# A change to a kernel

A Trainium2 kernel in raw Bass. Each change is traced through the code before it is run; then its result is given, and at the end why.

## The inputs

From the reference program:

~~~python
kernel_name = 'mk_dlrm_tower_d1_rec_r8_2b36f3'
~~~

The reference program's inputs, by name, type and shape:

~~~text
dense_ctx: float32 [2048, 16]
ids: int32 [2048, 16]
tbl_0: float32 [1250, 256]
tbl_1: float32 [12500, 256]
tbl_2: float32 [1000, 256]
tbl_3: float32 [12500, 256]
tbl_4: float32 [1250, 256]
tbl_5: float32 [1250, 256]
tbl_6: float32 [12500, 256]
tbl_7: float32 [12500, 256]
tbl_8: float32 [1000, 256]
tbl_9: float32 [12500, 256]
tbl_10: float32 [1250, 256]
tbl_11: float32 [12500, 256]
tbl_12: float32 [1250, 256]
tbl_13: float32 [12500, 256]
tbl_14: float32 [1000, 256]
tbl_15: float32 [1000, 256]
W_top1: float32 [64, 512]
b_top1: float32 [512]
W_top2: float32 [512, 256]
b_top2: float32 [256]
W_top3: float32 [256, 1]
L0_rec_Ws: float32 [3, 16, 256]
L0_rec_bs: float32 [3, 16]
~~~

## The kernel

This version passes the check below. Parts that the changes do not touch are left out, as marked.

~~~python
from contextlib import ExitStack
import numpy as np
# ... lines 3 to 9 stand in the diff
ACT = mybir.ActivationFunctionType
AX = mybir.AxisListType
VOCABS = [1250, 12500, 1000, 12500, 1250, 1250, 12500, 12500, 1000, 12500, 1250, 12500, 1250, 12500, 1000, 1000]
P = 128
BATCH = 2048
F = 16
E = 256
EC = E // P
ROWS = P // F
TILES = BATCH // ROWS
PAIR = 2
STEPS = TILES // PAIR
GROUPS = BATCH // P
PER = STEPS // GROUPS
TILES_G = PAIR * PER
BLOCKS = PAIR * EC * ROWS
WRAP = F + F // 2
SHIFTS = F // 2
PAIRS = SHIFTS * F + F // 2
SUM_COLS = PAIR * PAIRS
J = 4
R = P // J
G4 = F // 4
DENSE = 16
HID1, HID2 = 512, 256
H1, H2 = HID1 // P, HID2 // P
EMB_RING = 8
EMB_T_RING = 16
PRODS_RING = 3
# ... lines 39 to 46 stand in the diff
FOLD = (14, 19)
REDUCE = (16, 20)
RELU_ADD = 19
# ... lines 50 to 53 left out
LAST, PREV = GROUPS - 1, GROUPS - 2
ROUND_AT = {PER * g + ROUNDS[k] + q: (k, g, q) for g in range(GROUPS) for k in range(2) for q in range(TURNS)
            if PER * g + ROUNDS[k] + q < STEPS}
END_ROUNDS = [(0, LAST, 0), (1, PREV, 0), (0, LAST, 1), (1, PREV, 1), (1, LAST, 0), (1, LAST, 1)]
ROUND_NO = {of: n for n, of in enumerate([ROUND_AT[s] for s in sorted(ROUND_AT)] + END_ROUNDS)}
SIDE_ORDER = sorted([(PER * g + at, what, g) for g in range(GROUPS) for what, at in
# ... lines 60 to 65 stand in the diff
    return g if rest == 0 and 0 <= g < GROUPS else None
# ... lines 67 to 73 stand in the diff
        def sb(name, shape, dt=FP32):
            return ctx.enter_context(nc.sbuf_tensor(name, shape, dt))
        def ps(name, shape):
            return ctx.enter_context(nc.psum_tensor(name, shape, FP32))
        def sem(name):
            return ctx.enter_context(nc.semaphore(name))
        emb = sb("emb", [P, EMB_RING, PAIR * E])
        emb_t = sb("emb_t", [P, EMB_T_RING, BLOCKS * WRAP])
        prods = sb("prods", [P, PRODS_RING, BLOCKS * PAIRS])
        relu0 = sb("relu0", [P, 2, PAIR, PAIRS - F])
# ... lines 84 to 93 stand in the diff
        w_sb = sb("w_sb", [P, EC, 2, 2 * F])
# ... lines 95 to 110 stand in the diff
        sample_sb = sb("sample_sb", [P, R])
        fold_sb = sb("fold_sb", [P, R])
        h0 = sb("h0", [P, 2, P])
        w1_sb = sb("w1_sb", [2 * CAT, HID1])
        w2_sb = sb("w2_sb", [P, H1, HID2])
        w3_sb = sb("w3_sb", [P, H2])
        b_cols = sb("b_cols", [P, H1 + H2])
        h1 = sb("h1", [P, 2, HID1])
        h2 = sb("h2", [P, 2, HID2])
        y_sb = sb("y_sb", [P, GROUPS])
        turn_ps = ps("turn_ps", [P, 2, PAIR * E])
        sum_ps = ps("sum_ps", [P, 2, 512])
        outer_ps = ps("outer_ps", [P, J, 512])
        SIDE = slice(SUM_COLS + F, SUM_COLS + F + P)
# ... lines 125 to 138 stand in the diff
        emb_t_first = sem("emb_t_first")
        prods_first = sem("prods_first")
        turned = sem("turned")
# ... lines 142 to 150 left out
        z0_taken = sem("z0_taken")
        proj_done = sem("proj_done")
        proj_ready = sem("proj_ready")
        z_wide_ready = [sem(f"z_wide_ready{k}") for k in range(2)]
# ... lines 155 to 160 stand in the diff
        h1_done = sem("h1_done")
        h1_ready = sem("h1_ready")
        h2_done = sem("h2_done")
# ... lines 164 to 168 left out
        zeros_out = sem("zeros_out")
        z_out = sem("z_out")
        z_wide_in = sem("z_wide_in")
# ... lines 172 to 178 stand in the diff
            if earlier:
                kind, n = earlier[-1]
                done, count = {"z0": (z0_taken, n + 1), "z_t": (h0_ready, n + 1), "h2a": (h2_ready, H2 * n + 1),
                               "h2b": (h2_ready, H2 * n + 2), "y": (y_ready, n + 1)}[kind]
                eng.wait_ge(done, count)
        def turned_rows(k):
            if k in (2, 3):
                return outer_ps[:, k - 2, :]
            return turn_ps[:, k % 2, :]
# ... lines 188 to 193 left out
        def multiply(eng, k, b0, b1, own, done):
# ... lines 195 to 197 left out
            every = own.rearrange("p n (u f) -> p n u f", u=1).broadcast_to([P, b1 - b0, SHIFTS - 1, F])
            out = prod_blocks(k)[:, b0:b1, F:SHIFTS * F].rearrange("p n (s f) -> p n s f", f=F)
            eng.tensor_tensor(out, every, shifted, ALU.mult).then_inc(done, 1)
        block = ctx.enter_context(nc.Block())
# ... lines 202 to 219 stand in the diff
            sp.dma_start(b_cols[:, 0:H1], b_cols1).then_inc(top_in, 16)
            sp.dma_start(b_cols[:, H1:], b_cols2).then_inc(top_in, 16)
            sp.wait_ge(zeros_ready, 1)
            for n in range(2):
                sp.dma_start(z_spread_dram[n], z_wide[:, 0, :, :].rearrange("p q n -> p (q n)")).then_inc(zeros_out, 16)
            for g in range(LAST):
                z = z_spread_dram[g % 2]
                sp.wait_ge(zeros_out, 2 * 16)
# ... lines 228 to 234 stand in the diff
                sp.dma_start(z_wide[:, 0, :, :].rearrange("p q n -> p (q n)"), z).then_inc(z_wide_in, 16)
            sp.wait_ge(y_ready, GROUPS - 1)
            sp.dma_start(y_out, y_sb[:]).then_inc(y_stored, 16)
# ... lines 238 to 244 stand in the diff
                if k < STEPS:
                    if t == 0:
                        at_least(pool, turned, k - EMB_RING + 1)
                    rows = rows_sb[:, PAIR * k + t:PAIR * k + t + 1].bitcast(UINT32)
                    nc.gpsimd.indirect_dma_start(
                        out=emb[:, k % EMB_RING, t * E:(t + 1) * E], out_offset=None, in_=tables,
                        in_offset=bass.IndirectOffsetOnAxis(ap=rows, axis=0)).then_inc(
                            gathered_first if (k, t) == (0, 0) else gathered[k % EMB_RING], 16)
            def half_shift(k):
                if k < STEPS:
# ... lines 255 to 259 left out
                    nc.gpsimd.tensor_tensor(prod_blocks(k)[:, :, SHIFTS * F:], x[:, :, 0:SHIFTS], x[:, :, SHIFTS:F],
                                            ALU.mult).then_inc(prods_other[k % PRODS_RING], 1)
# ... lines 262 to 265 left out
            def z0_spread(g):
                pool.wait_ge(z0_ready, g + 1)
                at_least(pool, z0_done, g)
                z = z0_rows[:, g % 2, :].rearrange("p (q j u) -> p j q u", j=J, u=1).broadcast_to([P, J, G4, ROWS])
                m = row_sb[:].rearrange("p (a b r) -> p a b r", a=1, b=1).broadcast_to([P, J, G4, ROWS])
                nc.gpsimd.tensor_tensor(z0_diag[:].rearrange("p (j q r) -> p j q r", j=J, q=G4), z, m,
                                        ALU.mult).then_inc(diag_ready, 1)
            def z_spread(g):
# ... lines 274 to 280 stand in the diff
                                        ALU.mult).then_inc(z_wide_ready[1], 1)
            for k in range(LEAD):
# ... lines 283 to 285 left out
            pool.wait_ge(later_in, N_LATER * 16)
            for slot in range(-1, STEPS):
# ... lines 288 to 291 left out
                if (g := group_at(slot, Z0_DIAG)) is not None:
                    z0_spread(g)
                if (g := group_at(slot, Z_BUILD)) is not None:
                    z_spread(g)
            z_spread(PREV)
        @block.vector
        def _(dve):
            dve.wait_ge(ids_in, 16)
            most, offset = (ids_sb[:, TILES + n:TILES + n + 1].bitcast(FP32) for n in range(2))
            nc.vector.tensor_scalar(rows_sb[:, 0:FIRST_ROWS], ids_sb[:, 0:FIRST_ROWS], 0.0, most, ALU.max, ALU.min).then_inc(setup, 1)
            nc.vector.tensor_scalar(rows_sb[:, FIRST_ROWS:], ids_sb[:, FIRST_ROWS:TILES], 0.0, most, ALU.max, ALU.min).then_inc(setup, 1)
            dve.wait_ge(setup, 1)
# ... lines 304 to 330 stand in the diff
                    first = 0
                    if k == 0:
                        first = BLOCKS // PAIR
                        dve.wait_ge(emb_t_first, 2)
                        multiply(nc.vector, k, 0, first, first_tile().rearrange("p (n f) -> p n f", f=F), prods_first)
                    dve.wait_ge(emb_t_ready, 2 * (k + 1))
                    at_least(dve, sums_done, k - PRODS_RING + 1)
                    multiply(nc.vector, k, first, vector_blocks(k), own[:, first:vector_blocks(k), :], prods_dve)
            def finish0(g):
                dve.wait_ge(relu0_ready, 3 * PER * (g + 1))
                at_least(dve, diag_ready, g - 1)
                nc.vector.tensor_reduce(z0_rows[:, g % 2, :], own0[:, g % 2, :, :], AX.X, ALU.add).then_inc(z0_ready, 1)
            def turn_proj(g):
                dve.wait_ge(proj_done, g + 1)
                if g >= PT_RING:
                    dve.wait_ge(outer_done, ROUND_NO[1, g - PT_RING, TURNS - 1] + 1)
                nc.vector.transpose(proj_b[:, g % PT_RING, :].rearrange("p (f m) -> p f m", f=F),
                                    outer_ps[:, PROJ_BANK, :].rearrange("p (s f) -> p f s", f=F)).then_inc(proj_ready, 1)
            def relu_add(g):
                n = ROUND_NO[1, g, 1]
# ... lines 351 to 364 stand in the diff
                z = z0_rows[:, LAST % 2, :].rearrange("p (q j u) -> p j q u", j=J, u=1).broadcast_to([P, J, G4, ROWS])
                m = row_sb[:].rearrange("p (a b r) -> p a b r", a=1, b=1).broadcast_to([P, J, G4, ROWS])
                nc.vector.tensor_tensor(z0_diag[:].rearrange("p (j q r) -> p j q r", j=J, q=G4), z, m,
                                        ALU.mult).then_inc(diag_ready, 1)
            def z_spread_last(k, z):
                m = sample_sb[:].rearrange("p (q r a) -> p q r a", q=1, a=1)
                nc.vector.tensor_tensor(z_wide[:, k, :, :].rearrange("p q (r a) -> p q r a", a=4),
                                        z.rearrange("p (q u a) -> p q u a", q=G4, u=1).broadcast_to([P, G4, R, 4]),
                                        m.broadcast_to([P, G4, R, 4]), ALU.mult).then_inc(z_wide_ready[k], 1)
# ... lines 374 to 393 stand in the diff
                    finish0(g)
                if (g := group_at(slot, TURN_P)) is not None:
# ... lines 396 to 420 stand in the diff
            nc.vector.tensor_copy(h0[:, LAST % 2, :], sum_ps[:, 0, 0:P]).then_inc(h0_ready, 1)
            relu_hidden1_odd(LAST, sum_ps[:, 1, :])
        @block.scalar
        def _(act):
# ... lines 425 to 431 stand in the diff
                    old = k - EMB_T_RING
                    at_least(act, sums_done, old + 1)
                    at_least(act, proj_done, old // PER + 1)
                    src = turned_rows(k).rearrange("p (n f) -> p n f", f=F)
                    out = emb_blocks(k)
                    half = BLOCKS // PAIR if k == 0 else 0
                    nc.scalar.copy(out[:, half:, 0:F], src[:, half:, :]).then_inc(emb_t_ready, 1)
                    nc.scalar.copy(out[:, half:, F:WRAP], src[:, half:, 0:F // 2]).then_inc(emb_t_ready, 1)
            def take_first_tile():
                act.wait_ge(turned_first, 1)
                src = first_tile().rearrange("p (n f) -> p n f", f=F)
                out = emb_blocks(0)[:, 0:BLOCKS // PAIR, :]
                nc.scalar.copy(out[:, :, 0:F], src).then_inc(emb_t_first, 1)
                nc.scalar.copy(out[:, :, F:WRAP], src[:, :, 0:F // 2]).then_inc(emb_t_first, 1)
# ... lines 446 to 452 left out
            def relu_pairs(k):
                if k < STEPS:
                    g, i = divmod(k, PER)
                    act.wait_ge(sums_done, k + 1)
                    if i == 0:
                        at_least(act, z0_ready, g - 1)
                    for t in range(PAIR):
                        nc.scalar.activation(relu0[:, k % 2, t, :], sum_ps[:, k % 2, t * PAIRS + F:(t + 1) * PAIRS], ACT.Relu,
                                             bias=bias_twice[:, 0:1], scale=2.0,
                                             accum_out=own0[:, g % 2, PAIR * i + t, F:F + 1]).then_inc(relu0_ready, 1)
                    own = sum_ps[:, k % 2, 0:SUM_COLS].rearrange("p (t k) -> p t k", k=PAIRS)[:, :, 0:F]
                    nc.scalar.activation(own0[:, g % 2, PAIR * i:PAIR * (i + 1), 0:F], own, ACT.Relu,
                                         bias=bias_sb[:, 0:1]).then_inc(relu0_ready, 1)
# ... lines 466 to 473 stand in the diff
                nc.scalar.activation(h2[:, g % 2, i * P:(i + 1) * P], src, ACT.Relu,
                                     bias=b_cols[:, H1 + i:H1 + i + 1]).then_inc(h2_ready, 1)
# ... lines 476 to 486 stand in the diff
                    act.wait_ge(y_done, g + 1)
                    nc.scalar.copy(y_sb[:, g:g + 1], sum_ps[:, slot % 2, SUM_COLS + F:SUM_COLS + F + 1]).then_inc(y_ready, 1)
            def relu_hidden1(g):
                act.wait_ge(h1_done, g + 1)
                at_least(act, h2_done, H2 * (g - 1))
                for i in range(H1):
                    src = outer_ps[:, H1_BANK + i % 2, i // 2 * P:(i // 2 + 1) * P]
                    nc.scalar.activation(h1[:, g % 2, i * P:(i + 1) * P], src, ACT.Relu,
                                         bias=b_cols[:, i:i + 1]).then_inc(h1_ready, 1)
            def relu_hidden1_even(g, bank):
                act.wait_ge(h1_done, g + 1)
                act.wait_ge(h2_done, H2 * (g - 1))
                for i in (0, 2):
                    nc.scalar.activation(h1[:, g % 2, i * P:(i + 1) * P], bank[:, i // 2 * P:(i // 2 + 1) * P], ACT.Relu,
                                         bias=b_cols[:, i:i + 1]).then_inc(h1_ready, 1)
# ... lines 502 to 508 stand in the diff
                squares(k)
            for slot in range(STEPS):
                if slot == HIDDEN1 - 2:
                    act.wait_ge(top_in, N_TOP * 16)
                if slot - 1 in ROUND_AT and (ROUND_AT[slot - 1][0], ROUND_AT[slot - 1][2]) != (1, 1):
                    relu_round(*ROUND_AT[slot - 1])
                if (g := group_at(slot - 1, HIDDEN1)) is not None:
# ... lines 516 to 523 left out
                    take_side(slot, *SIDE_AT[slot])
                if slot != 1:
# ... lines 526 to 532 stand in the diff
            relu_half(0, LAST, 1, outer_ps[:, 0:2, :])
            relu_half(1, PREV, 1, turn_ps[:])
            relu_half(1, LAST, 0, outer_ps[:, 0:2, :])
            relu_half(1, LAST, 1, turn_ps[:])
            act.wait_ge(y_done, LAST - 1)
            nc.scalar.copy(y_sb[:, LAST - 2:LAST - 1], outer_ps[:, 2, 0:1]).then_inc(y_ready, 1)
            act.wait_ge(z_t_done, LAST)
            nc.scalar.copy(h0[:, PREV % 2, :], outer_ps[:, 1, 0:P]).then_inc(h0_ready, 1)
            relu_hidden1_even(PREV, outer_ps[:, 2, :])
            relu_hidden1_even(LAST, turn_ps[:, 1, :])
            relu_hidden2(PREV, 0, turn_ps[:, 0, 0:P])
            relu_hidden2(PREV, 1, outer_ps[:, 1, 0:P])
            relu_hidden2(LAST, 0, outer_ps[:, 0, 0:P])
            relu_hidden2(LAST, 1, outer_ps[:, 2, 0:P])
            act.wait_ge(y_done, GROUPS)
            nc.scalar.copy(y_sb[:, PREV:], sum_ps[:, 0, 0:2]).then_inc(y_ready, 1)
        @block.tensor
        def _(pe):
# ... lines 551 to 556 left out
            def turn(k):
                if k < STEPS:
# ... lines 559 to 565 left out
                    for i in range(PAIR * EC):
                        if (k, i) == (0, EC):
                            last.then_inc(turned_first, 1)
# ... lines 569 to 574 left out
                        last = nc.tensor.transpose(out[:, i * P:(i + 1) * P], emb[:, k % EMB_RING, i * P:(i + 1) * P],
                                                   ident_sb[:])
                    last.then_inc(turned, 1)
            def sum_pairs(k):
                if k < STEPS:
# ... lines 580 to 583 left out
                    pe.wait_ge(prods_other[k % PRODS_RING], N_OTHER * (k // PRODS_RING + 1))
                    x = prods[:, k % PRODS_RING, :].rearrange("p (t c r k) -> p c r t k", t=PAIR, c=EC, r=ROWS)
# ... lines 586 to 591 stand in the diff
                                    pe.wait_ge(outer_relu, ROUND_NO[1, g - 1, TURNS - 1] + 1)
                                last = nc.tensor.matmul(sum_ps[s * 2 * F:(s + 1) * 2 * F, k % 2, 0:SUM_COLS], w_sb[:, c, odd, :],
                                                        x[:, c, 2 * s + odd, :, :], start=c == 0 and odd == 0,
                                                        stop=c == EC - 1 and odd == 1)
                    last.then_inc(sums_done, 1)
# ... lines 597 to 603 stand in the diff
                    last = nc.tensor.matmul(out, w2_sb[:, a, i * P:(i + 1) * P], h1[:, g % 2, a * P:(a + 1) * P],
                                            start=a == 0, stop=a == H1 - 1)
                last.then_inc(h2_done, 1)
            def output(g, out):
                pe.wait_ge(h2_ready, H2 * (g + 1))
                for i in range(H2):
                    last = nc.tensor.matmul(out, h2[:, g % 2, i * P:(i + 1) * P], w3_sb[:, i:i + 1], start=i == 0, stop=i == H2 - 1)
                last.then_inc(y_done, 1)
            def side(slot, what, g):
# ... lines 613 to 615 left out
                if what == "z0":
                    pe.wait_ge(diag_ready, g + 1)
                    nc.tensor.matmul(sum_ps[:, slot % 2, SUM_COLS:SUM_COLS + F], z0_diag[:], own_sb[:],
                                     start=True, stop=True).then_inc(z0_done, 1)
                elif what == "z_t":
                    turn_features(g, sum_ps[:, slot % 2, SIDE])
                elif what in ("h2a", "h2b"):
                    pe.wait_ge(h1_ready, H1 * (g + 1))
                    hidden2(g, 0 if what == "h2a" else 1, sum_ps[:, slot % 2, SIDE])
                else:
                    output(g, sum_ps[:, slot % 2, SUM_COLS + F:SUM_COLS + F + 1])
# ... lines 627 to 660 stand in the diff
                                                                         a=2, t=PAIR, c=EC, r=ROWS)
                for c in range(EC):
                    for j in range(J):
                        last = nc.tensor.matmul(outer_ps[j * R:(j + 1) * R, PROJ_BANK, :], wp_sb[:, c, :],
                                                x[:, j // 2, j % 2, c, :, :, 0:F], start=c == 0, stop=c == EC - 1)
# ... lines 666 to 686 stand in the diff
                pe.wait_ge(end_relu_dve, n)
            def hidden1(g, banks):
                pe.wait_ge(h0_ready, g + 1)
                for i in range(H1):
                    rows = slice(i % 2 * CAT, (i % 2 + 1) * CAT)
                    last = nc.tensor.matmul(banks[i % 2][:, i // 2 * P:(i // 2 + 1) * P], w1_sb[rows, i * P:(i + 1) * P],
                                            h0[rows, g % 2, :], start=True, stop=True)
                last.then_inc(h1_done, 1)
# ... lines 695 to 697 left out
            pe.wait_ge(consts_in, N_CONSTS * 16)
            h1_banks = (outer_ps[:, H1_BANK, :], outer_ps[:, H1_BANK + 1, :])
# ... lines 700 to 707 stand in the diff
                    turn(3)
                    pe.wait_ge(prods_first, 1)
# ... lines 710 to 715 left out
                if slot == STEPS - 1:
                    pe.wait_ge(outer_relu, ROUND_NO[0, PREV, 1] + 1)
# ... lines 718 to 720 left out
                if (g := group_at(slot, PROJ)) is not None:
                    project(g)
                for k in range(2):
                    if (g := group_at(slot, FOLD[k])) is not None and (k, g) != (0, PREV):
                        fold(k, g)
                if slot in ROUND_AT:
                    outer_round(*ROUND_AT[slot])
                if (g := group_at(slot, HIDDEN1)) is not None and slot < STEPS - 1:
# ... lines 729 to 736 stand in the diff
            pe.wait_ge(relu0_ready, 3 * STEPS)
            pe.wait_ge(y_ready, LAST - 2)
            pe.wait_ge(diag_ready, GROUPS)
            nc.tensor.matmul(sum_ps[:, 1, SUM_COLS:SUM_COLS + F], z0_diag[:], own_sb[:], start=True, stop=True).then_inc(z0_done, 1)
            hidden2(LAST - 2, 1, turn_ps[:, 0, 0:P])
            pe.wait_ge(proj_ready, GROUPS)
            pe.wait_ge(z_ready[0], LAST)
            pe.wait_ge(z_wide_ready[0], 1)
            end_round(0, LAST, 0, outer)
            pe.wait_ge(z_wide_ready[1], LAST)
            pe.wait_ge(h2_ready, H2 * (LAST - 1))
            pe.wait_ge(z0_taken, GROUPS)
            end_round(1, PREV, 0, other)
            wait_end_relus(0, LAST, 0)
            end_round(0, LAST, 1, outer)
# ... lines 752 to 762 stand in the diff
            end_round(1, LAST, 1, other)
# ... lines 764 to 772 stand in the diff
            pe.wait_ge(h1_ready, H1 * (LAST - 1) + 2)
            pe.wait_ge(h1_ready_dve, 2)
            hidden2(PREV, 0, turn_ps[:, 0, 0:P])
            hidden1(LAST, (turn_ps[:, 1, :], sum_ps[:, 1, :]))
            hidden2(PREV, 1, outer_ps[:, 1, 0:P])
            pe.wait_ge(h1_ready, H1 * (LAST - 1) + 4)
# ... lines 779 to 781 left out
            output(PREV, sum_ps[:, 0, 0:1])
            output(LAST, sum_ps[:, 0, 1:2])
def shape_constants():
    row_of = np.arange(P) // F
    field_of = np.arange(P) % F
    in_32 = np.arange(P) % R
# ... lines 788 to 798 stand in the diff
    x = {name: np.asarray(a) for name, a in inputs.items()}
    ids = x["ids"].reshape(GROUPS, J, G4, ROWS, F).transpose(3, 4, 0, 2, 1).reshape(P, TILES)
    w = x["L0_rec_Ws"].reshape(3, F, EC, P).transpose(3, 0, 2, 1)
    w_cols = np.zeros((P, EC, 2, 2 * F), w.dtype)
# ... lines 803 to 818 stand in the diff
    arrays = {name: np.ascontiguousarray(a) for name, a in arrays.items()}
    nc = bacc.Bacc("TRN2", target_bir_lowering=False, num_devices=1)
    args = [nc.dram_tensor(name, a.shape, mybir.dt.from_np(a.dtype), kind="ExternalInput").ap() for name, a in arrays.items()]
    y = nc.dram_tensor("y", (P, GROUPS), FP32, kind="ExternalOutput").ap()
    build(nc, *args, y)
    r = run_bass_kernel_spmd(nc, [arrays], core_ids=[0])
    return np.ascontiguousarray(r.results[0]["y"].T).reshape(BATCH, 1)
~~~

## The check

Each version is built for the chip and then run in the instruction-level simulator with its race detector on. The run must end, and the outputs must be finite and agree with the reference within bounds. A version can fail by a data race, a semaphore race, a deadlock, NaN or inf, wrong values, a read of memory that it has not written, or a refusal by the build. The simulator fills memory that was never written with NaN and refuses most reads of bytes that still belong to an earlier tile. The race detector takes semaphore waits and drains, with what follows from them, as order. Queue order serves between TensorE's matmuls and transposes, except in the row-tile case below; on another engine it does not order a compute instruction's write after an earlier compute instruction's read, whatever the distance. It also counts as data races, when nothing orders them, two engines on one PSUM bank and 32-partition quadrant, reads included; two matmuls from different row tiles of one tiling mode into one bank and quadrant; and two Pool instructions in which different Q7 cores both read or both write the same 16 partitions, the cores being counted from each operand's start partition. A wait on an engine's compute instruction covers its earlier compute instructions. Most reads of SBUF or PSUM bytes last written under another tensor's name are refused, padding included.

## Change 1, to the kernel above

~~~diff
--- before.py
+++ after.py
@@ -3,7 +3,6 @@
 import concourse.bass as bass
 from concourse import mybir
 FP32 = mybir.dt.float32
-BF16 = mybir.dt.bfloat16
 INT32 = mybir.dt.int32
 UINT32 = mybir.dt.uint32
 ALU = mybir.AluOpType
@@ -39,8 +38,8 @@
 PT_RING = 2
 LEAD = 3
 FIRST_ROWS = 4 * PAIR
-HALF_G = 2
-TURNS = G4 // HALF_G
+TURNS = 2
+HALF_F = F // TURNS
 PROJ, Z0_FIN, TURN_P, Z0_DIAG, Z0_SUM = 11, 9, 12, 9, 10
 Z_BUILD = 16
 ROUNDS = (12, 16)
@@ -60,6 +59,7 @@
                      (("z0", Z0_SUM), ("z_t", Z_T), ("h2a", HIDDEN2[0]), ("h2b", HIDDEN2[1]), ("y", OUTPUT))])
 SIDE_AT = {s: (what, g) for s, what, g in SIDE_ORDER}
 CAT = 3 * F + DENSE
+Z_AT = (DENSE, DENSE + F, DENSE + 2 * F)
 PROJ_BANK, FOLD_BANK, H1_BANK = 0, (0, 1), 2
 def group_at(slot, offset):
     g, rest = divmod(slot - offset, PER)
@@ -67,7 +67,7 @@
 def at_least(eng, sem, value):
     if value > 0:
         eng.wait_ge(sem, value)
-def build(nc, tables, ids_t, ident, w_cols, biases, bias_rows, bias_parts, w_proj, own_field, row_mask,
+def build(nc, tables, ids_t, ident, w_cols, biases, bias_fo, bias_cat, w_proj, own_field, row_mask,
           sample_mask, fold_sel, dense_b, w_top1, b_cols1, w_top2, b_cols2, w_top3, y_out):
     ctx = ExitStack()
     with ctx:
@@ -84,10 +84,11 @@
         own0 = sb("own0", [P, 2, TILES_G, F + 1])
         z0_rows = sb("z0_rows", [P, 2, TILES_G])
         z0_diag = sb("z0_diag", [P, P])
-        z_cat = sb("z_cat", [P, GROUPS, CAT])
+        z_cat = sb("z_cat", [P, GROUPS, CAT + R - F])
+        z_sum = sb("z_sum", [P, 2, R])
         z_wide = sb("z_wide", [P, 2, G4, R * 4])
         proj_b = sb("proj_b", [P, PT_RING, F * 2 * F])
-        relu_k = sb("relu_k", [P, 2, TURNS, J, HALF_G, F * F])
+        relu_k = sb("relu_k", [P, 2, TURNS, J, F * R])
         ids_sb = sb("ids_sb", [P, TILES + 2], INT32)
         rows_sb = sb("rows_sb", [P, TILES], INT32)
         ident_sb = sb("ident_sb", [P, P])
@@ -95,16 +96,10 @@
         wp_sb = sb("wp_sb", [P, EC, 2 * F])
         bias_sb = sb("bias_sb", [P, 1])
         bias_twice = sb("bias_twice", [P, 1])
-        bias_in = sb("bias_in", [P, 2 * F])
-        parts_sb = sb("parts_sb", [P, 3])
-        bias_hi = sb("bias_hi", [P, 2 * F], BF16)
-        bias_mid = sb("bias_mid", [P, 2 * F], BF16)
-        bias_lo = sb("bias_lo", [P, 2 * F], BF16)
-        rest_hi = sb("rest_hi", [P, 2 * F])
-        rest_mid = sb("rest_mid", [P, 2 * F])
-        bias_part = sb("bias_part", [P, 2, 2 * F])
-        bias_wide = sb("bias_wide", [P, 2, F * F], BF16)
-        ones_sb = sb("ones_sb", [P, P], BF16)
+        bias_k = sb("bias_k", [P, 2])
+        bias_less = sb("bias_less", [P, 1])
+        bias_feat = sb("bias_feat", [P, 1])
+        bias_all = sb("bias_all", [P, 1])
         own_sb = sb("own_sb", [P, F])
         row_sb = sb("row_sb", [P, ROWS])
         z_spread_dram = [nc.dram_tensor(f"z_spread{n}", (P, F * R), FP32, kind="Internal").ap() for n in range(2)]
@@ -125,14 +120,13 @@
         ids_in = sem("ids_in")
         ident_in = sem("ident_in")
         consts_in = sem("consts_in")
-        bias_in_done = sem("bias_in_done")
         later_in = sem("later_in")
         top_in = sem("top_in")
         setup = sem("setup")
         rows_first = sem("rows_first")
         rows_ready = sem("rows_ready")
-        ones_ready = sem("ones_ready")
-        bias_ready = sem("bias_ready")
+        bias_less_ready = sem("bias_less_ready")
+        bias_all_ready = sem("bias_all_ready")
         gathered = [sem(f"gathered{j}") for j in range(EMB_RING)]
         gathered_first = sem("gathered_first")
         turned_first = sem("turned_first")
@@ -155,6 +149,7 @@
         outer_done = sem("outer_done")
         outer_relu = sem("outer_relu")
         fold_done = [sem(f"fold_done{k}") for k in range(2)]
+        z_summed = [sem(f"z_summed{k}") for k in range(2)]
         z_ready = [sem(f"z_ready{k}") for k in range(2)]
         z_t_done = sem("z_t_done")
         h0_ready = sem("h0_ready")
@@ -172,7 +167,7 @@
         end_relu_act = sem("end_relu_act")
         end_relu_dve = sem("end_relu_dve")
         h1_ready_dve = sem("h1_ready_dve")
-        N_CONSTS, N_BIAS, N_LATER, N_TOP = 2, 2, 5, 6
+        N_CONSTS, N_LATER, N_TOP = 4, 5, 6
         N_OTHER = 3
         def wait_side(eng, slot):
             earlier = [(kind, n) for at, kind, n in SIDE_ORDER if at <= slot and (slot - at) % 2 == 0]
@@ -202,18 +197,18 @@
         @block.sync
         def _(sp):
             sp.dma_start(ids_sb[:], ids_t).then_inc(ids_in, 16)
-            sp.dma_start(bias_in[:], bias_rows).then_inc(bias_in_done, 16)
-            sp.dma_start(parts_sb[:], bias_parts).then_inc(bias_in_done, 16)
             sp.dma_start(ident_sb[:], ident).then_inc(ident_in, 16)
             sp.dma_start(w_sb[:], w_cols).then_inc(consts_in, 16)
             sp.dma_start(bias_sb[:], biases).then_inc(consts_in, 16)
+            sp.dma_start(bias_k[:], bias_fo).then_inc(consts_in, 16)
+            sp.dma_start(bias_feat[:], bias_cat).then_inc(consts_in, 16)
             sp.dma_start(wp_sb[:], w_proj).then_inc(later_in, 16)
             sp.dma_start(own_sb[:], own_field).then_inc(later_in, 16)
             sp.dma_start(row_sb[:], row_mask).then_inc(later_in, 16)
             sp.dma_start(sample_sb[:], sample_mask).then_inc(later_in, 16)
             sp.dma_start(fold_sb[:], fold_sel).then_inc(later_in, 16)
             sp.wait_ge(gathered[2], PAIR * 16)
-            sp.dma_start(z_cat[:, :, 3 * F:], dense_b).then_inc(top_in, 16)
+            sp.dma_start(z_cat[:, :, 0:DENSE], dense_b).then_inc(top_in, 16)
             sp.dma_start(w1_sb[:], w_top1).then_inc(top_in, 16)
             sp.dma_start(w2_sb[:], w_top2).then_inc(top_in, 16)
             sp.dma_start(w3_sb[:], w_top3).then_inc(top_in, 16)
@@ -228,7 +223,7 @@
                 sp.wait_ge(z0_taken, g + 1)
                 for j in range(J):
                     diagonal = bass.AP(z.tensor, z.offset + j * R * F * R, [[F * R + 4, R], [R * 4, G4], [1, 4]])
-                    sp.dma_start(diagonal, z_cat[j * R:(j + 1) * R, g, 0:F].rearrange("p (q a) -> p q a", q=G4)).then_inc(z_out, 16)
+                    sp.dma_start(diagonal, z_cat[j * R:(j + 1) * R, g, Z_AT[0]:Z_AT[0] + F].rearrange("p (q a) -> p q a", q=G4)).then_inc(z_out, 16)
                 sp.wait_ge(z_out, J * 16 * (g + 1))
                 if g > 0:
                     sp.wait_ge(outer_done, ROUND_NO[0, g - 1, TURNS - 1] + 1)
@@ -238,7 +233,6 @@
             sp.wait_ge(y_stored, 16)
         @block.gpsimd
         def _(pool):
-            nc.gpsimd.memset(ones_sb[:], 1.0).then_inc(ones_ready, 1)
             nc.gpsimd.memset(z_wide[:, 0, :, :].rearrange("p q n -> p (q n)"), 0.0).then_inc(zeros_ready, 1)
             pool.wait_ge(rows_first, 1)
             def gather(k, t):
@@ -274,7 +268,7 @@
                 pool.wait_ge(z_ready[0], g + 1)
                 if g > 0:
                     pool.wait_ge(outer_done, ROUND_NO[1, g - 1, TURNS - 1] + 1)
-                z = z_cat[:, g, F:2 * F].rearrange("p (q u a) -> p q u a", q=G4, u=1)
+                z = z_cat[:, g, Z_AT[1]:Z_AT[1] + F].rearrange("p (q u a) -> p q u a", q=G4, u=1)
                 m = sample_sb[:].rearrange("p (q r a) -> p q r a", q=1, a=1)
                 nc.gpsimd.tensor_tensor(z_wide[:, 1, :, :].rearrange("p q (r a) -> p q r a", a=4),
                                         z.broadcast_to([P, G4, R, 4]), m.broadcast_to([P, G4, R, 4]),
@@ -304,27 +298,6 @@
             nc.vector.tensor_scalar(rows_sb[:, 0:FIRST_ROWS], rows_sb[:, 0:FIRST_ROWS], offset, None, ALU.add).then_inc(rows_first, 1)
             dve.wait_ge(setup, 2)
             nc.vector.tensor_scalar(rows_sb[:, FIRST_ROWS:], rows_sb[:, FIRST_ROWS:], offset, None, ALU.add).then_inc(rows_ready, 1)
-            dve.wait_ge(bias_in_done, N_BIAS * 16)
-            nc.vector.tensor_copy(bias_hi[:], bias_in[:]).then_inc(setup, 1)
-            dve.wait_ge(setup, 3)
-            nc.vector.tensor_tensor(rest_hi[:], bias_in[:], bias_hi[:], ALU.subtract).then_inc(setup, 1)
-            dve.wait_ge(setup, 4)
-            nc.vector.tensor_copy(bias_mid[:], rest_hi[:]).then_inc(setup, 1)
-            dve.wait_ge(setup, 5)
-            nc.vector.tensor_tensor(rest_mid[:], rest_hi[:], bias_mid[:], ALU.subtract).then_inc(setup, 1)
-            dve.wait_ge(setup, 6)
-            nc.vector.tensor_copy(bias_lo[:], rest_mid[:]).then_inc(setup, 1)
-            dve.wait_ge(setup, 7)
-            nc.vector.tensor_scalar(bias_part[:, 0, :], bias_hi[:], parts_sb[:, 0:1], None, ALU.mult).then_inc(setup, 1)
-            dve.wait_ge(setup, 8)
-            nc.vector.scalar_tensor_tensor(out=bias_part[:, 1, :], in0=bias_mid[:], scalar=parts_sb[:, 1:2],
-                                           in1=bias_part[:, 0, :], op0=ALU.mult, op1=ALU.add).then_inc(setup, 1)
-            dve.wait_ge(setup, 9)
-            nc.vector.scalar_tensor_tensor(out=rest_mid[:], in0=bias_lo[:], scalar=parts_sb[:, 2:3],
-                                           in1=bias_part[:, 1, :], op0=ALU.mult, op1=ALU.add).then_inc(setup, 1)
-            dve.wait_ge(setup, 10)
-            b = rest_mid[:].rearrange("p (k u o) -> p k u o", k=2, u=1).broadcast_to([P, 2, F, F])
-            nc.vector.tensor_copy(bias_wide[:].rearrange("p k (f o) -> p k f o", o=F), b).then_inc(bias_ready, 1)
             def products(k):
                 if k < STEPS:
                     own = turned_rows(k).rearrange("p (n f) -> p n f", f=F)
@@ -351,14 +324,16 @@
                 dve.wait_ge(outer_done, n + 1)
                 dve.wait_ge(outer_relu, n)
                 at_least(dve, fold_done[1], g)
-                first, second = (relu_k[:, 1, q, :, :, :].rearrange("p j h n -> p (j h n)") for q in range(TURNS))
-                nc.vector.scalar_tensor_tensor(out=second, in0=outer_ps[:].rearrange("p j n -> p (j n)"), scalar=0.0,
+                first, second = (relu_k[:, 1, q, :, :].rearrange("p j n -> p (j n)") for q in range(TURNS))
+                nc.vector.scalar_tensor_tensor(out=second, in0=outer_ps[:].rearrange("p j n -> p (j n)"), scalar=bias_less[:],
                                                in1=first, op0=ALU.max, op1=ALU.add).then_inc(outer_relu, 1)
-            def reduce_fields(k, g):
+            def reduce_fields(k, g, src):
                 dve.wait_ge(fold_done[k], g + 1)
-                nc.vector.tensor_reduce(z_cat[:, g, (k + 1) * F:(k + 2) * F],
-                                        outer_ps[:, FOLD_BANK[k], 0:P].rearrange("p (f o) -> p o f", o=F),
-                                        AX.X, ALU.add).then_inc(z_ready[k], 1)
+                nc.vector.tensor_reduce(z_sum[:, k, :], src.rearrange("p (r a) -> p r a", r=R), AX.X, ALU.add).then_inc(z_summed[k], 1)
+                dve.wait_ge(z_summed[k], g + 1)
+                if k == 1:
+                    dve.wait_ge(z_ready[0], g + 1)
+                nc.vector.transpose(z_cat[:, g, Z_AT[k + 1]:Z_AT[k + 1] + R], z_sum[:, k, :]).then_inc(z_ready[k], 1)
             def z0_spread_last():
                 dve.wait_ge(z0_ready, GROUPS)
                 dve.wait_ge(z0_done, LAST)
@@ -374,20 +349,17 @@
             def relu_half(k, g, q, src):
                 dve.wait_ge(outer_done, ROUND_NO[k, g, q] + 1)
                 dve.wait_ge(fold_done[k], g)
-                nc.vector.tensor_scalar(relu_k[:, k, q, 2:, :, :].rearrange("p j h n -> p j (h n)"), src, 0.0, None,
-                                        ALU.max).then_inc(end_relu_dve, 1)
+                nc.vector.tensor_scalar(relu_k[:, k, q, 2:, :], src, bias_k[:, k:k + 1], 0.0, ALU.add, ALU.max).then_inc(end_relu_dve, 1)
             def relu_hidden1_odd(g, bank):
                 dve.wait_ge(h1_done, g + 1)
                 dve.wait_ge(h2_done, H2 * (g - 1))
                 for i in (1, 3):
                     nc.vector.tensor_scalar(h1[:, g % 2, i * P:(i + 1) * P], bank[:, i // 2 * P:(i // 2 + 1) * P], b_cols[:, i:i + 1], 0.0,
                                             ALU.add, ALU.max).then_inc(h1_ready_dve, 1)
-            def reduce_last(k, g, src):
-                dve.wait_ge(fold_done[k], g + 1)
-                nc.vector.tensor_reduce(z_cat[:, g, (k + 1) * F:(k + 2) * F], src.rearrange("p (f o) -> p o f", o=F),
-                                        AX.X, ALU.add).then_inc(z_ready[k], 1)
             for slot in range(STEPS):
                 products(slot)
+                if slot == RELU_ADD - 1:
+                    dve.wait_ge(bias_less_ready, 1)
                 if (g := group_at(slot, RELU_ADD)) is not None:
                     relu_add(g)
                 if (g := group_at(slot, Z0_FIN)) is not None:
@@ -396,25 +368,25 @@
                     turn_proj(g)
                 for k in range(2):
                     if (g := group_at(slot, REDUCE[k])) is not None:
-                        reduce_fields(k, g)
+                        reduce_fields(k, g, outer_ps[:, FOLD_BANK[k], 0:P])
             turn_proj(LAST)
             finish0(LAST)
             z0_spread_last()
-            reduce_last(0, PREV, outer_ps[:, 1, 0:F * F])
+            reduce_fields(0, PREV, outer_ps[:, 1, 0:P])
             dve.wait_ge(z0_done, GROUPS)
             z_spread_last(0, sum_ps[:, 1, SUM_COLS:SUM_COLS + F])
             relu_half(0, LAST, 0, outer_ps[:, 2:, :])
             relu_half(1, PREV, 0, sum_ps[:])
             relu_half(0, LAST, 1, outer_ps[:, 2:, :])
             relu_half(1, PREV, 1, sum_ps[:])
-            reduce_last(0, LAST, outer_ps[:, 0, 0:F * F])
+            reduce_fields(0, LAST, outer_ps[:, 0, 0:P])
             dve.wait_ge(z_ready[0], GROUPS)
             dve.wait_ge(outer_done, ROUND_NO[1, PREV, 1] + 1)
-            z_spread_last(1, z_cat[:, LAST, F:2 * F])
-            reduce_last(1, PREV, turn_ps[:, 0, 0:F * F])
+            z_spread_last(1, z_cat[:, LAST, Z_AT[1]:Z_AT[1] + F])
+            reduce_fields(1, PREV, turn_ps[:, 0, 0:P])
             relu_half(1, LAST, 0, outer_ps[:, 2:, :])
             relu_half(1, LAST, 1, sum_ps[:])
-            reduce_last(1, LAST, outer_ps[:, 0, 0:F * F])
+            reduce_fields(1, LAST, outer_ps[:, 0, 0:P])
             relu_hidden1_odd(PREV, outer_ps[:, 3, :])
             dve.wait_ge(z_t_done, GROUPS)
             dve.wait_ge(h1_done, LAST - 1)
@@ -425,7 +397,10 @@
             act.wait_ge(consts_in, N_CONSTS * 16)
             nc.scalar.activation(h1[:, 0, 0:1], bias_sb[:], ACT.Relu)
             nc.scalar.mul(bias_twice[:], bias_sb[:], 2.0).then_inc(bias_twice_ready, 1)
+            nc.scalar.mul(bias_less[:], bias_k[:, 1:2], -1.0).then_inc(bias_less_ready, 1)
+            nc.scalar.mul(bias_all[:], bias_feat[:], float(HALF_F * F)).then_inc(bias_all_ready, 1)
             act.wait_ge(bias_twice_ready, 1)
+            act.wait_ge(bias_all_ready, 1)
             def take_turned(k):
                 if k < STEPS:
                     act.wait_ge(turned, k + 1)
@@ -466,8 +441,8 @@
             def relu_round(k, g, q):
                 act.wait_ge(outer_done, ROUND_NO[k, g, q] + 1)
                 at_least(act, fold_done[k], g)
-                nc.scalar.activation(relu_k[:, k, q, :, :, :].rearrange("p j h n -> p (j h n)"),
-                                     outer_ps[:].rearrange("p j n -> p (j n)"), ACT.Relu).then_inc(outer_relu, 1)
+                nc.scalar.activation(relu_k[:, k, q, :, :].rearrange("p j n -> p (j n)"), outer_ps[:].rearrange("p j n -> p (j n)"),
+                                     ACT.Relu, bias=bias_k[:, k:k + 1]).then_inc(outer_relu, 1)
             def relu_hidden2(g, i, src):
                 act.wait_ge(h2_done, H2 * g + i + 1)
                 at_least(act, y_done, g - 1)
@@ -476,11 +451,11 @@
             def take_side(slot, what, g):
                 if what == "z0":
                     act.wait_ge(z0_done, g + 1)
-                    nc.scalar.copy(z_cat[:, g, 0:F], sum_ps[:, slot % 2, SUM_COLS:SUM_COLS + F]).then_inc(z0_taken, 1)
+                    nc.scalar.copy(z_cat[:, g, Z_AT[0]:Z_AT[0] + F], sum_ps[:, slot % 2, SUM_COLS:SUM_COLS + F]).then_inc(z0_taken, 1)
                 elif what == "z_t":
                     act.wait_ge(z_t_done, g + 1)
                     at_least(act, h1_done, g - 1)
-                    nc.scalar.copy(h0[:, g % 2, :], sum_ps[:, slot % 2, SIDE]).then_inc(h0_ready, 1)
+                    nc.scalar.activation(h0[:, g % 2, :], sum_ps[:, slot % 2, SIDE], ACT.Identity, bias=bias_all[:, 0:1]).then_inc(h0_ready, 1)
                 elif what in ("h2a", "h2b"):
                     relu_hidden2(g, 0 if what == "h2a" else 1, sum_ps[:, slot % 2, SIDE])
                 else:
@@ -502,7 +477,7 @@
             def relu_half(k, g, q, src):
                 act.wait_ge(outer_done, ROUND_NO[k, g, q] + 1)
                 act.wait_ge(fold_done[k], g)
-                nc.scalar.activation(relu_k[:, k, q, 0:2, :, :].rearrange("p j h n -> p j (h n)"), src, ACT.Relu).then_inc(end_relu_act, 1)
+                nc.scalar.activation(relu_k[:, k, q, 0:2, :], src, ACT.Relu, bias=bias_k[:, k:k + 1]).then_inc(end_relu_act, 1)
             take_first_tile()
             for k in range(3):
                 take_turned(k)
@@ -526,7 +501,7 @@
                     squares(ahead)
             relu_hidden2(LAST - 2, 0, sum_ps[:, 0, SIDE])
             act.wait_ge(z_wide_ready[0], 1)
-            nc.scalar.copy(z_cat[:, LAST, 0:F], sum_ps[:, 1, SUM_COLS:SUM_COLS + F]).then_inc(z0_taken, 1)
+            nc.scalar.copy(z_cat[:, LAST, Z_AT[0]:Z_AT[0] + F], sum_ps[:, 1, SUM_COLS:SUM_COLS + F]).then_inc(z0_taken, 1)
             relu_hidden2(LAST - 2, 1, turn_ps[:, 0, 0:P])
             relu_half(0, LAST, 0, outer_ps[:, 0:2, :])
             relu_half(1, PREV, 0, turn_ps[:])
@@ -586,6 +561,8 @@
                     for c in range(EC):
                         for odd in range(2):
                             for s in range(ROWS // 2):
+                                if (c, odd, s) == (1, 1, 1) and (g := group_at(k, ROUNDS[0])) is not None:
+                                    pe.wait_ge(z_wide_in, 16 * (g + 1))
                                 if (c, odd, s) == (1, 1, 2) and k > 0:
                                     wait_gathered(k + 3)
                                 if (c, odd, s) == (1, 1, 3) and (g := group_at(k, PROJ)) is not None and g > 0:
@@ -597,7 +574,7 @@
             def turn_features(g, out):
                 pe.wait_ge(z_ready[1], g + 1)
                 for half in range(2):
-                    last = nc.tensor.matmul(out[half * CAT:(half + 1) * CAT, :], z_cat[:, g, :], ident_sb[:], start=True, stop=True)
+                    last = nc.tensor.matmul(out[half * CAT:(half + 1) * CAT, :], z_cat[:, g, 0:CAT], ident_sb[:], start=True, stop=True)
                 last.then_inc(z_t_done, 1)
             def hidden2(g, i, out):
                 for a in range(H1):
@@ -627,34 +604,25 @@
             def outer_round(k, g, q):
                 if q > 0:
                     pe.wait_ge(outer_relu, ROUND_NO[k, g, q])
-                b = bias_wide[:, k, :].rearrange("p (h n) -> p h n", h=1).broadcast_to([P, HALF_G, F * F])
-                for j in range(J):
-                    if q == 0 and j == 0:
-                        pe.wait_ge(proj_ready if k == 0 else z_ready[0], g + 1)
+                for j in reversed(range(J)):
+                    if q == 0 and j == 3 and k == 0:
+                        pe.wait_ge(proj_ready, g + 1)
+                    if q == 0 and j == 3 and k == 1:
+                        pe.wait_ge(z_wide_ready[1], g + 1)
+                    if q == 0 and j == 2 and k == 1:
+                        at_least(pe, h1_ready, H1 * g)
                     if q == 0 and j == 1 and k == 0:
                         at_least(pe, z_ready[1], g)
-                    if q == 0 and j == 2 and k == 1:
-                        at_least(pe, h1_ready, H1 * g)
-                    if q == 0 and j == 3 and k == 0:
-                        pe.wait_ge(z_wide_in, 16 * (g + 1))
-                    if q == 0 and j == 3 and k == 1:
-                        pe.wait_ge(z_wide_ready[1], g + 1)
-                    nc.tensor.matmul(outer_ps[:, j, :], ones_sb[j * R:(j + 1) * R, :], b[j * R:(j + 1) * R, :, :],
-                                     start=True, stop=False)
-                products_of_round(k, g, q, [outer_ps[:, j, :] for j in range(J)])
+                    last = outer_product(k, g, q, j, outer_ps[:, j, :])
+                last.then_inc(outer_done, 1)
             def end_round(k, g, q, banks):
-                b = bias_wide[:, k, :].rearrange("p (h n) -> p h n", h=1).broadcast_to([P, HALF_G, F * F])
                 for j in range(J):
-                    nc.tensor.matmul(banks[j], ones_sb[j * R:(j + 1) * R, :], b[j * R:(j + 1) * R, :, :], start=True, stop=False)
-                products_of_round(k, g, q, banks)
-            def products_of_round(k, g, q, banks):
-                y = proj_b[:, g % PT_RING, :].rearrange("p (f k o) -> p k f o", f=F, k=2)
-                for h in range(HALF_G):
-                    for j in range(J):
-                        last = nc.tensor.matmul(banks[j][:, h * F * F:(h + 1) * F * F],
-                                                z_wide[j * R:(j + 1) * R, k, q * HALF_G + h, :],
-                                                y[j * R:(j + 1) * R, k, :, :], start=False, stop=h == HALF_G - 1)
+                    last = outer_product(k, g, q, j, banks[j])
                 last.then_inc(outer_done, 1)
+            def outer_product(k, g, q, j, out):
+                y = proj_b[j * R:(j + 1) * R, g % PT_RING, :].rearrange("p (n k) -> p k n", k=2)
+                return nc.tensor.matmul(out, y[:, k, q * HALF_F * F:(q + 1) * HALF_F * F],
+                                        z_wide[j * R:(j + 1) * R, k, :, :].rearrange("p q n -> p (q n)"), start=True, stop=True)
             def project(g):
                 pe.wait_ge(emb_t_ready, 2 * PER * (g + 1))
                 x = emb_t[:, g % 2 * PER:(g % 2 + 1) * PER, :].rearrange("p (q a) (t c r w) -> p a t c q r w",
@@ -666,21 +634,19 @@
                 last.then_inc(proj_done, 1)
             def fold(k, g):
                 pe.wait_ge(outer_relu, ROUND_NO[k, g, TURNS - 1] + 1)
-                first = k * HALF_G
-                for q in range(first, G4):
-                    for half in range(2):
-                        for j in range(J):
-                            last = nc.tensor.matmul(outer_ps[j * R:(j + 1) * R, FOLD_BANK[k], 0:P], fold_sb[:],
-                                                    relu_k[:, k, q // HALF_G, j, q % HALF_G, half * P:(half + 1) * P],
-                                                    start=(q, half) == (first, 0), stop=(q, half) == (G4 - 1, 1))
+                for q in range(k, TURNS):
+                    last = add_round(k, q, outer_ps[:, FOLD_BANK[k], 0:P], q == k, q == TURNS - 1)
                 last.then_inc(fold_done[k], 1)
             def end_fold(k, g, q, out):
-                for h in range(HALF_G):
-                    for j in range(J):
-                        last = nc.tensor.matmul(out[j * R:(j + 1) * R, :], fold_sb[:], relu_k[:, k, q, j, h, :],
-                                                start=q == 0 and h == 0, stop=q == TURNS - 1 and h == HALF_G - 1)
+                last = add_round(k, q, out, q == 0, q == TURNS - 1)
                 if q == TURNS - 1:
                     last.then_inc(fold_done[k], 1)
+            def add_round(k, q, out, first, final):
+                for n in range(G4):
+                    for j in range(J):
+                        last = nc.tensor.matmul(out[j * R:(j + 1) * R, :], fold_sb[:], relu_k[:, k, q, j, n * P:(n + 1) * P],
+                                                start=first and n == 0, stop=final and n == G4 - 1)
+                return last
             def wait_end_relus(k, g, q):
                 n = END_ROUNDS.index((k, g, q)) + 1
                 pe.wait_ge(end_relu_act, n)
@@ -700,8 +666,6 @@
             for slot in range(STEPS):
                 if slot == PROJ:
                     pe.wait_ge(later_in, N_LATER * 16)
-                    pe.wait_ge(ones_ready, 1)
-                    pe.wait_ge(bias_ready, 1)
                 if slot == HIDDEN1 - 2:
                     pe.wait_ge(top_in, N_TOP * 16)
                 if slot == 0:
@@ -729,8 +693,8 @@
                     hidden1(g, h1_banks)
             outer = [outer_ps[:, j, :] for j in range(J)]
             other = [turn_ps[:, 0, :], turn_ps[:, 1, :], sum_ps[:, 0, :], sum_ps[:, 1, :]]
-            end_fold(0, PREV, 0, outer_ps[:, 1, 0:F * F])
-            end_fold(0, PREV, 1, outer_ps[:, 1, 0:F * F])
+            end_fold(0, PREV, 0, outer_ps[:, 1, 0:P])
+            end_fold(0, PREV, 1, outer_ps[:, 1, 0:P])
             pe.wait_ge(h1_ready, H1 * (LAST - 1))
             pe.wait_ge(relu0_ready, 3 * (STEPS - 1))
             hidden2(LAST - 2, 0, sum_ps[:, 0, SIDE])
@@ -752,11 +716,11 @@
             wait_end_relus(1, PREV, 0)
             end_round(1, PREV, 1, other)
             wait_end_relus(0, LAST, 1)
-            end_fold(0, LAST, 0, outer_ps[:, 0, 0:F * F])
-            end_fold(0, LAST, 1, outer_ps[:, 0, 0:F * F])
+            end_fold(0, LAST, 0, outer_ps[:, 0, 0:P])
+            end_fold(0, LAST, 1, outer_ps[:, 0, 0:P])
             wait_end_relus(1, PREV, 1)
-            end_fold(1, PREV, 0, turn_ps[:, 0, 0:F * F])
-            end_fold(1, PREV, 1, turn_ps[:, 0, 0:F * F])
+            end_fold(1, PREV, 0, turn_ps[:, 0, 0:P])
+            end_fold(1, PREV, 1, turn_ps[:, 0, 0:P])
             pe.wait_ge(z_wide_ready[1], GROUPS)
             end_round(1, LAST, 0, outer)
             pe.wait_ge(z_ready[1], LAST)
@@ -764,9 +728,9 @@
             wait_end_relus(1, LAST, 0)
             output(LAST - 2, outer_ps[:, 2, 0:1])
             turn_features(PREV, outer_ps[:, 1, 0:P])
-            end_fold(1, LAST, 0, outer_ps[:, 0, 0:F * F])
+            end_fold(1, LAST, 0, outer_ps[:, 0, 0:P])
             wait_end_relus(1, LAST, 1)
-            end_fold(1, LAST, 1, outer_ps[:, 0, 0:F * F])
+            end_fold(1, LAST, 1, outer_ps[:, 0, 0:P])
             pe.wait_ge(y_ready, LAST - 1)
             hidden1(PREV, (outer_ps[:, 2, :], outer_ps[:, 3, :]))
             turn_features(LAST, sum_ps[:, 0, 0:P])
@@ -788,11 +752,10 @@
     return dict(
         id_limits=np.tile(np.stack([np.array(VOCABS) - 1, np.cumsum([0] + VOCABS[:-1])], axis=1).astype(np.float32), (ROWS, 1)),
         ident=np.eye(P, dtype=np.float32),
-        bias_parts=(in_32[:, None] == np.arange(3)[None, :]).astype(np.float32),
         own_field=(field_of[:, None] == np.arange(F)[None, :]).astype(np.float32),
         row_mask=(row_of[:, None] == np.arange(ROWS)[None, :]).astype(np.float32),
         sample_mask=(in_32[:, None] == np.arange(R)[None, :]).astype(np.float32),
-        fold_sel=(np.arange(P)[:, None] // 4 == np.arange(R)[None, :]).astype(np.float32))
+        fold_sel=(field_of[:, None] == np.arange(R)[None, :] % F).astype(np.float32))
 def kernel(**inputs):
     import concourse.bacc as bacc
     from concourse.bass_utils import run_bass_kernel_spmd
@@ -803,16 +766,19 @@
     w_cols[:, :, 0, :F] = w[:, 0]
     w_cols[:, :, 1, F:] = w[:, 0]
     b = x["L0_rec_bs"]
+    b_cat = np.zeros((P, 1), b.dtype)
+    b_cat[Z_AT[2]:CAT, 0] = b_cat[CAT + Z_AT[2]:, 0] = b[2]
+    w_top1 = np.concatenate([x["W_top1"][3 * F:], x["W_top1"][:3 * F]], axis=0)
     const = shape_constants()
     arrays = {
         "tables": np.concatenate([x[f"tbl_{i}"] for i in range(F)], axis=0),
         "ids_t": np.concatenate([ids, const["id_limits"].view(np.int32)], axis=1), "ident": const["ident"],
         "w_cols": w_cols, "biases": np.tile(b[0].reshape(F, 1), (ROWS, 1)),
-        "bias_rows": np.tile(b[1:3].reshape(1, 2 * F), (P, 1)), "bias_parts": const["bias_parts"],
-        "w_proj": w[:, 1:3].transpose(0, 2, 1, 3).reshape(P, EC, 2 * F),
+        "bias_fo": np.tile(b[1:3].T, (P // F, 1)), "bias_cat": b_cat,
+        "w_proj": w[:, 1:3].transpose(0, 2, 3, 1).reshape(P, EC, 2 * F),
         "own_field": const["own_field"], "row_mask": const["row_mask"], "sample_mask": const["sample_mask"],
         "fold_sel": const["fold_sel"], "dense_b": x["dense_ctx"].reshape(GROUPS, P, DENSE).transpose(1, 0, 2),
-        "w_top1": np.concatenate([x["W_top1"], x["W_top1"]], axis=0), "b_cols1": x["b_top1"].reshape(H1, P).T,
+        "w_top1": np.concatenate([w_top1, w_top1], axis=0), "b_cols1": x["b_top1"].reshape(H1, P).T,
         "w_top2": x["W_top2"].reshape(H1, P, HID2).transpose(1, 0, 2), "b_cols2": x["b_top2"].reshape(H2, P).T,
         "w_top3": x["W_top3"].reshape(H2, P).T,
     }
~~~

### Trace

1. Hunks in order.
 - Constants: TURNS=2 written out, HALF_F=8, Z_AT=(16,32,48); BF16 gone.
 - Buffers: z_cat row 64→80, z_sum [P,2,32] new, relu_k [P,2,2,4,512]; the bf16 bias tensors and ones_sb replaced by bias_k, bias_less, bias_feat, bias_all.
 - Semaphores: bias_in_done, ones_ready, bias_ready out; bias_less_ready, bias_all_ready, z_summed[2] in; N_CONSTS 2→4.
 - SP: two new constant loads, dense to columns 0:16, z0 read at Z_AT[0]. Pool: ones memset gone, z1 read at Z_AT[1].
 - DVE: bias split gone; relu_add uses bias_less; reduce_fields is reduce plus transpose; relu_half adds bias.
 - ACT: bias in the relus, Identity with bias_all in take_side.
 - PE: z_wide_in wait moved into sum_pairs; outer_round runs j=3..0 with one matmul per bank; outer_product swaps operands; fold goes through add_round.
 - Host: bias, w_proj, w_top1 and fold_sel layouts.

2. Layout of the product. `w[:, 1:3].transpose(0, 2, 3, 1)` makes the projection column m = 2·o+k, so proj_b holds f·32+2·o+k, and `"p (n k) -> p k n"` gives n = 16f+o. Turn q takes n in [128q,128q+128): 8 fields × 16 outputs on 128 output partitions. The moving operand is 4·128 = 512 columns, one fp32 bank. Each j (32 rows) has its own bank, so different row tiles do not share one. Legal, and the stationary step of 2 elements is small.

3. Bias. Partition p has o = p%16, and `np.tile(b[1:3].T, (P // F, 1))` puts b[1 + k][o] there. For in-loop k=1, `scalar=bias_less[:]` gives max(x,−b) = relu(x+b)−b, short by b on 8·16 = 128 terms. `float(HALF_F * F)` = 128 restores it at h0 rows 48:64 and 112:128. Groups 14 and 15 use relu_half with the full bias, and their h0 copies have no extra bias. RELU_ADD reaches 8·13+19 = 123, so g=13 is the last. Consistent.

4. Fold. fold_sel sums p%16 into 32 columns, o twice; the output per j is [32, (r a)]. The reduce over a gives z_sum[j·32+o, r], and the 32×32 transpose gives z_cat[j·32+r, o]. k=0 writes columns 32:64, k=1 writes 48:80, the row end. Does k=0's duplicate overwrite z2? `dve.wait_ge(z_ready[0], g + 1)` puts k=1 later. Pool's and SP's reads (32:48, 16:32) miss the overlap, and turn_features reads 0:64, all written. w_top1 is rotated to match.

5. z_sum rewritten after the earlier transpose's read. For k=0, group g in the loop: reduce (1,g-1) already waited z_ready[0]≥g. For k=1: PE waited `at_least(pe, z_ready[1], g)` in round (0,g), before fold (1,g) that the reduce awaits. Tail: `pe.wait_ge(z_ready[0], LAST)` and `pe.wait_ge(z_ready[1], LAST)` precede the last folds. Ordered.

6. Constants. consts_in receives w_sb, bias_sb, bias_k, bias_feat = 64 = 4·16. DVE's bias_less_ready wait at slot 18 follows ACT's consts_in wait and so also covers bias_k. bias_all_ready is awaited on ACT. The setup count stops at 2 for rows. The removed ones/bias tensors free more than z_cat's 1024 B and z_sum's 256 B take.

7. Moved z_wide_in: sum_pairs(8g+12) waits 16(g+1), g≤14. SP needs z0_taken g+1, from ACT around slot 8g+10, and outer_done of (0,g-1,1), at slot 8g+5. Both lie earlier, so there is no cycle.

8. Now the reversed banks. For k=0, bank 3 first: banks 2 and 3 were last read by relu_add(g-1) at slot 8g+11, and sum_pairs at PROJ waits outer_relu of (1,g-1,1). Bank 1 waits z_ready[1], and bank 0 is behind proj_ready. Covered.

9. For k=1, the old order met `j == 2` first: h1_ready ≥ H1·g, and bank 3 followed it. hidden1 uses `(outer_ps[:, H1_BANK, :], outer_ps[:, H1_BANK + 1, :])`, banks 2 and 3, and ACT reads both: i=1 and i=3 from bank 3. In the new order j=3 comes first with only `pe.wait_ge(z_wide_ready[1], g + 1)`, and the h1_ready wait comes on j=2, after the matmul into bank 3 was issued. Does z_wide_ready[1] imply those reads?

10. Its chain: Pool z_spread(g) ← z_ready[0] g+1 ← DVE reduce ← fold(0,g) at PE slot 8g+14 ← outer_relu of (0,g,1), ACT slot 8g+14. HIDDEN1's value is left out, but `slot < STEPS - 1` beside group_at(slot, HIDDEN1) points to HIDDEN1 ≡ 7 mod 8, and after REDUCE[1]=20 that is 23. Then hidden1(g-1) runs at PE slot 8g+15 and relu_hidden1(g-1) at ACT slot 8g+16, later on ACT than the relu in the chain. The chain does not contain it.

11. Trip g=1: hidden1(0) at PE slot 23, round (1,1,0) at slot 24. sum_pairs(24) lies between; its visible waits concern products, which ACT serves earlier, and gathered rows. z_spread(1) can finish while ACT still reads bank 3 for i=3. PE then overwrites bank 3: a write against an unordered ACT read, in all four quadrants. The PSUM page of the Trainium skill says two engines on one bank and quadrant collide, with no arbitration.

12. Could something hidden order it? An "h2a" side waits h1_ready H1·(g+1) for its group. If HIDDEN2[0] were 24, it would run in this slot before outer_round and cover the reads; that value and the side call's line are left out. The j==2 wait would then be superfluous.

13. Tail: end_round's banks have the tail's relu and h1 waits, with the same tensors and order as before. No new suspect there.

14. The arithmetic closes. The one open fault is bank 3 in outer_round k=1, j=3, written ahead of the h1_ready wait. Unless the unseen side slot covers it, the race detector should report it at g=1. Forecast: a data race.

Verdict before the run: it fails with a data race (chance of passing: 36 in 100).

### Result

The version failed with a data race.

~~~text
PsumBankConflict: PSUM bank conflict (core 0): PE WRITE(outer_ps) and the earlier Activation READ(outer_ps) both use PSUM bank 7, partitions 0-31, and nothing orders them: the earlier instruction is Activation instruction #168 and engine PE is only synchronized with Activation instructions through #160.
Prior Instruction I-2729 : ACT Activation out=[dt.float32@h1_set+384:[[1024, 128], [1, 128]]] in=[dt.float32@outer_ps_set+1664:[[2048, 128], [1, 128]], dt.float32@b_cols_set+3:[[6, 128], [1, 1]], 1, 0] func=ActivationFunctionType.Relu  update:S[h1_ready]++1
Current Instruction I-5153 :  PE Matmult wait:S[z_wide_ready1]>=2 out=[dt.float32@outer_ps_set+1536:[[2048, 128], [1, 512]]] in=[dt.float32@z_wide_set+98816:[[1024, 32], [1, 512]], dt.float32@proj_b_set+98817:[[1024, 32], [2, 128]]] start_tensor_calc=True stop_tensor_calc=True tile_size=(32, 128) tile_position=(96, 0) 
~~~

## Trying a fix

Steps 9 to 11 found this fault. The message's PE Matmult, `z_wide_ready1` >= 2, is round (1,1,0) writing bank j=3 at offset 1536. Activation #168, offset 1664 into h1+384, is `relu_hidden1(0)` at i=3. PE is synchronized only through #160.

~~~diff
--- before.py
+++ after.py
@@ -610,5 +610,5 @@
                     if q == 0 and j == 3 and k == 1:
                         pe.wait_ge(z_wide_ready[1], g + 1)
-                    if q == 0 and j == 2 and k == 1:
+                    if q == 0 and j == 3 and k == 1:
                         at_least(pe, h1_ready, H1 * g)
                     if q == 0 and j == 1 and k == 0:
~~~

The `h1_ready` wait for H1·g now precedes the matmul into bank 3, so all four reads of `relu_hidden1(g-1)` from banks 2 and 3 are ordered before both writes. The count is unchanged, and no PE increment stood between the old and new places, so no new deadlock arises. Space is unchanged. The remaining risk is a second race or wrong values that the first report hid, in the left-out lines, the fold or the bias layout. Chance of passing: 88 in 100.

The patched version passed the check.

The pass confirms that the moved wait orders the hidden-layer reads before the bank 3 write, and that the first report hid no further fault that the check can find; the patched version was not run on a chip. The patch cures the fault and keeps the reversed bank order. The wait on all four reads is not more than bank 3 needs, since the last of them, i=3, reads bank 3 itself.

## Why change 1 failed

The deciding rule is on the PSUM page of the Trainium skill: accesses of two engines to one bank and quadrant must be ordered, since the hardware does not arbitrate. Before the change j ran upward, so the wait at j=2 preceded both banks that `hidden1` uses. A run on the chip could go wrong too: collisions there raise an error and spoil reads, and the matmul can replace hidden-layer sums not yet read.

The trace in hindsight. The forecast was right. Steps 9 to 11 decided it, and they hold.

Step 10 inferred HIDDEN1 = 23 from a condition, since its value is left out, and step 12 raised a possible covering wait in an "h2a" side. The message settles that doubt: nothing unseen covered the read. The trace named no second fault, and the patched version, which moves only the h1_ready wait, showed none.

To carry over. When a loop over PSUM banks is reordered, check for each bank that some wait which covers its last reader still comes before the first write, especially where one wait guarded that bank and those after it in the old order.
